# A change to a kernel

A Trainium2 kernel in raw Bass. Each change is traced through the code before it is run; then its result is given, and at the end why.

## The inputs

From the reference program:

~~~python
kernel_name = 'mk_gnn_resnorm_d2_gnn_r16_1a518b'
~~~

The reference program's inputs, by name, type and shape:

~~~text
x: float32 [6250, 128]
src: int32 [106250]
dst: int32 [106250]
edge_attr_32: float32 [106250, 32]
edge_type_2: int32 [106250]
edge_type_8: int32 [106250]
edge_weight: float32 [106250]
L0_gnn_Wq: float32 [128, 128]
L0_gnn_Wk: float32 [128, 128]
L0_gnn_Wv: float32 [128, 128]
L0_gnn_rel_q: float32 [2, 128]
L0_gnn_rel_k: float32 [2, 128]
L0_gnn_rel_v: float32 [2, 128]
L0_gnn_Wt: float32 [32, 128]
L0_gnn_bt: float32 [128]
L0_gnn_Wd1: float32 [2, 64]
L0_gnn_bd1: float32 [64]
L0_gnn_Wd2: float32 [64, 8]
L0_gnn_bd2: float32 [8]
L0_gnn_decay_scale: float32 [8]
L0_gnn_c_mag: float32 []
L0_gnn_hyp_beta: float32 [8]
L0_gnn_logit_alpha: float32 [8]
L0_gnn_Wo: float32 [128, 128]
L0_gnn_bo: float32 [128]
L0_gnn_g1: float32 [128]
L0_gnn_be1: float32 [128]
L0_gnn_g2: float32 [128]
L0_gnn_be2: float32 [128]
L0_gnn_Wf1: float32 [128, 512]
L0_gnn_bf1: float32 [512]
L0_gnn_Wf2: float32 [512, 128]
L0_gnn_bf2: float32 [128]
L1_gnn_task_embedding: float32 [128]
L1_gnn_W_src: float32 [128, 128]
L1_gnn_b_src: float32 [128]
L1_gnn_W_dst: float32 [128, 128]
L1_gnn_b_dst: float32 [128]
L1_gnn_edge_emb: float32 [8, 128]
L1_gnn_att: float32 [4, 32]
L1_gnn_W_out: float32 [128, 128]
L1_gnn_b_out: float32 [128]
L1_gnn_norm_w: float32 [128]
L1_gnn_norm_b: float32 [128]
L1_gnn_W_film: float32 [128, 256]
L1_gnn_b_film: float32 [256]
~~~

## The kernel

This version passes the check below. Parts that the changes do not touch are left out, as marked.

~~~python
import math
from contextlib import ExitStack
import numpy as np
import concourse.bass as bass
from concourse import mybir
F32 = mybir.dt.float32
BF16 = mybir.dt.bfloat16
I32 = mybir.dt.int32
ALU = mybir.AluOpType
ACT = mybir.ActivationFunctionType
AX = mybir.AxisListType
ET = mybir.EngineType
P = 128
D = 128
BN = 120
NT = P - BN
G = 16
QS = 4
GROUPS = 4
BIG = 1e30
H0, H1 = 8, 4
TE_ROWS = 32
HID = 64
FF = 512
R_FIRST, R_LAST = 120, 121
LQ = 8
RQ = 16
JN = 4
W0, W1 = D + H0, D + H1
R0 = 3 * D + H0
LQ0, RQ0, LAG0, NQN = 4, 12, 7, 2
class Mark:
    def __init__(self, sem, per, credit=0):
        self.sem, self.per, self.credit = sem, per, credit
    def at(self, g, k):
        return g * self.per + (self.credit + k)
class Chain:
    def __init__(self, eng, sem, base=0):
        self.eng, self.sem, self.base, self.n = eng, sem, base, 0
    def did(self, ins):
        self.n += 1
        ins.then_inc(self.sem, 1)
# ... lines 43 to 49 left out
def bc(ap, axis, n):
    a = ap.unsqueeze(axis)
    shape = list(a.shape)
    shape[axis] = n
    return a.broadcast_to(shape)
# ... lines 55 to 57 left out
        self.tiles = n_tiles
        self.nb = math.ceil(n_nodes / BN)
        self.nbp = math.ceil(self.nb / 6) * 6
        self.steps = math.ceil((n_tiles + self.nb - 1) / (GROUPS * G)) * GROUPS * G
# ... lines 62 to 64 left out
def program(nc, io, sz):
    with ExitStack() as ctx:
# ... lines 67 to 75 left out
        join_tiles(nc, k, H1, W1, LQ * QS, k.d_top1, k.d_bound1, k.acc1, "1")
        nodes1(nc, k)
class Kept:
    def __init__(self, nc, ctx, io, sz):
        self.io, self.sz = io, sz
# ... lines 81 to 90 stand in the diff
        self.index0 = sb("index0", [P, S], I32)
        self.entry = sb("entry", [P, sz.etiles])
        self.joinf = sb("joinf", [P, sz.joins])
        self.joins = sb("joins", [2, sz.joins], I32)
# ... lines 95 to 100 left out
        self.pair = sb("pair", [P, RQ0 * QS * R0])
        self.retired = []
        self.gathered0 = [ctx.enter_context(nc.semaphore(f"gathered0{u}")) for u in range(RQ0)]
        self.gathered = [ctx.enter_context(nc.semaphore(f"gathered{u}")) for u in range(RQ)]
        self.meta_in = ctx.enter_context(nc.semaphore("meta_in"))
# ... lines 106 to 112 stand in the diff
        self.d_type2 = dr("d_type2", (S, P), BF16)
        self.d_typef = dr("d_typef", (S, P))
        self.d_time = dr("d_time", (S, P))
        self.d_decay = dr("d_decay", (S // (LQ0 * QS), P, P))
        self.d_top0 = dr("d_top0", (S // (LQ0 * QS), P, 2))
        self.d_bound0 = dr("d_bound0", (S, 2, W0))
        self.d_table1 = dr("d_table1", (nbp * BN, W1))
        self.d_types1 = dr("d_types1", (NT, W1))
        self.d_node = dr("d_node", (S, P), BF16)
        self.d_type8 = dr("d_type8", (S, P), BF16)
        self.d_gate = dr("d_gate", (S, P + 1))
# ... lines 124 to 127 left out
        self.d_bound1 = dr("d_bound1", (S, 2, W1))
# ... lines 129 to 144 left out
    def sb(name, shape, dt=F32):
        return ctx.enter_context(nc.sbuf_tensor(f"{prefix}_{name}", shape, dt))
    def pb(name, shape, dt=F32):
        return ctx.enter_context(nc.psum_tensor(f"{prefix}_{name}", shape, dt))
    def sem(name):
        s = ctx.enter_context(nc.semaphore(f"{prefix}_{name}"))
        if retired is not None:
            retired.append(s.num)
        return s
# ... lines 154 to 167 left out
def row(ap):
    return ap.rearrange("(a n) -> a n", a=1)
def prepare(nc, k):
    io, sz = k.io, k.sz
    T, S, NB = sz.tiles, sz.steps, sz.nb
    C = S // P if S % P == 0 else S // P + 1
    with ExitStack() as ctx:
        sb, pb, sem = stage(nc, ctx, "pre", k.retired)
        cut = Carve(k.big)
# ... lines 177 to 188 left out
        stepno_i = sb("stepno_i", [P, C], I32)
        stepno = sb("stepno", [P, C])
        tno = sb("tno", [P, C])
        bno = sb("bno", [P, C])
        gsum = sb("gsum", [P, C])
# ... lines 194 to 199 stand in the diff
        rden = sb("rden", [P, 1])
        la = sb("la", [P, H0])
        beta = sb("beta", [P, H0])
        sig = sb("sig", [P, 3, H0])
        wd = sb("wd", [1, HID])
# ... lines 205 to 212 stand in the diff
            def _(sp):
                def load(dst, src):
                    sp.dma_start(dst, src).then_inc(loaded, 16)
                sp.wait_ge(ident, 2)
                load(ends_i[:, 0, :], io["first"].partition_broadcast(P))
                load(ends_i[:, 1, :], io["last"].partition_broadcast(P))
# ... lines 219 to 229 left out
                for src, dst in ((both_i[:, 0, :], k.d_sched[0]), (both_i[:, 1, :], k.d_sched[1])):
                    if full:
                        sp.dma_start(dst[0:full * P].rearrange("(c p) -> p c", p=P), src[:, 0:full],
                                     allow_slow_non_contiguous=True).then_inc(sched, 16)
                        n += 16
                    if rest:
                        sp.dma_start(dst[full * P:S].rearrange("(p c) -> p c", c=1), src[0:rest, full:full + 1],
                                     allow_slow_non_contiguous=True).then_inc(sched, 16)
                        n += 16
                sp.wait_ge(vdone, 4)
                for a in range(2):
# ... lines 241 to 246 stand in the diff
            def _(pl):
                nc.gpsimd.memset(k.iden[:, :], 0.0).then_inc(ident, 1)
                nc.gpsimd.iota(io_i[:, :], pattern=[[1, P]], base=0, channel_multiplier=0).then_inc(pool, 1)
                nc.gpsimd.iota(stepno_i[:, :], pattern=[[P, C]], base=0, channel_multiplier=1).then_inc(pool, 1)
                nc.gpsimd.memset(k.wd1[:, :], 0.0).then_inc(ident, 1)
                pl.wait_ge(ident, 2)
                nc.gpsimd.affine_select(out=k.iden[:, :], in_=k.iden[:, :], compare_op=ALU.not_equal, fill=1.0,
                                        base=0, pattern=[[-1, P]], channel_multiplier=1).then_inc(pool, 1)
                pl.wait_ge(vdone, 3)
                nc.gpsimd.partition_all_reduce(tall[:, :], tmax[:, :], P, bass.bass_isa.ReduceOp.max).then_inc(pool, 1)
            @block.scalar
            def _(act):
                act.wait_ge(loaded, 16 * n_loads)
                nc.scalar.activation(sig[:, 0, :], la[:, :], ACT.Exp, scale=-1.0).then_inc(act_s, 1)
            @block.vector
            def _(dve):
                v = Chain(dve, vec)
# ... lines 264 to 269 stand in the diff
                dve.wait_ge(loaded, 16 * n_loads)
                v(V.tensor_copy(ends[:, :, :], ends_i[:, :, :]))
# ... lines 272 to 306 left out
                v(V.tensor_tensor(trow[0:2, 0:D].rearrange("p (h d) -> p h d", h=H0),
                                  rq[:, :].rearrange("p (h d) -> p h d", h=H0),
                                  bc(k.heads[0:2, 2, :], 2, D // H0), ALU.mult))
                v(V.tensor_copy(typesf[:, :], types[:, :]))
                v(V.tensor_reduce(tmax[:, :], typesf[:, :], AX.X, ALU.max))
                dve.sem_inc(vdone, 2)
                dve.wait_ge(pool, 4)
                v(V.tensor_scalar(tall[:, :], tall[:, :], 1.0, 1.0, ALU.add, ALU.max))
# ... lines 315 to 320 stand in the diff
    S = sz.steps
    C = S // P
    NX = sz.joins
    with ExitStack() as ctx:
        sb, pb, sem = stage(nc, ctx, "er", k.retired)
        cut = Carve(k.big)
# ... lines 327 to 334 left out
        gate = cut([P, C, P + 1])
# ... lines 336 to 353 left out
        vec, edge_major, ent_out, rows_done, ends_in, sched2, out, sched2_out, turned, kept, numbered = (sem(m) for m in (
# ... lines 355 to 478 left out
def tables0(nc, k):
    io, sz = k.io, k.sz
    NBP, S = sz.nbp, sz.steps
    GS = LQ0 * QS
# ... lines 483 to 485 left out
    with ExitStack() as ctx:
        sb, pb, sem = stage(nc, ctx, "tab", k.retired)
        qm = k.qm
        cut = Carve(k.pair)
# ... lines 490 to 499 left out
        feat = [sb(f"feat{u}", [5, 2, QS * P]) for u in range(2)]
# ... lines 501 to 510 left out
        loaded, mlp_in, vec, toact, fract, tdone, prepared, scaled_w = (sem(m) for m in (
            "loaded", "mlp_in", "vec", "toact", "fract", "tdone", "prepared", "scaled_w"))
        feat_in = [sem(f"feat_in{u}") for u in range(2)]
# ... lines 514 to 529 left out
        def live(i, j):
            return i is not None or 0 <= j < NGR
        with nc.Block() as block:
# ... lines 533 to 655 left out
            def _(act):
                A = nc.scalar
# ... lines 658 to 688 left out
            def _(pe):
                M = nc.tensor.matmul
                def hidden_layer(i, j):
# ... lines 692 to 694 left out
                    for p in range(2):
                        last = M(p_h[p][:, :], k.wd1[:, :], feat[j % 2][:, p, :], start=True, stop=True)
                    last.then_inc(hidden, 1)
                def emit(i, j):
# ... lines 699 to 712 left out
                    for p in range(2):
                        for t in range(QS):
                            last = M(p_d[j % 2][:, 0:P], w2[:, p * QS + t, :], hid[j % 2][p][:, t * P:(t + 1) * P],
                                     start=(p == 0 and t == 0), stop=(p == 1 and t == QS - 1))
                    last.then_inc(raw, 1)
                pe.wait_ge(scaled_w, 1)
# ... lines 719 to 730 stand in the diff
    return v if i is None else i * (RQ0 * per) + v
def edges0(nc, k):
    io, sz = k.io, k.sz
    NBP, S, T = sz.nbp, sz.steps, sz.tiles
    W = W0
    NQUAD = S // QS
    HEAD = 2 * RQ0
    NITER = (NQUAD - HEAD - LAG0 - 4) // RQ0
# ... lines 739 to 757 stand in the diff
        far = sb("far", [P, H0, GS])
        scaled_l = sb("scaled_l", [P, P])
        fwd = sb("fwd", [P, P])
        top = [sb(f"top{u}", [P, P]) for u in range(3)]
        below = sb("below", [P, P])
        ext = sb("ext", [P, P])
        wbd = sb("wbd", [P, QS, D])
        p_t = pb("p_t", [P, QS, D])
        p_q = pb("p_q", [P, QS, D])
        p_m = [pb(f"p_m{u}", [P, QS, D]) for u in range(2)]
        p_r = [pb(f"p_r{u}", [P, 2, 256]) for u in range(2)]
        p_l = pb("p_l", [P, 512])
        p_e = pb("p_e", [P, 512])
        weights_in, ready, idx_in = sem("weights_in"), sem("ready"), sem("idx_in")
        node_in, group_in, top_out, bound_out = ([sem(f"{m}{u}") for u in range(3)] for m in (
            "node_in", "group_in", "top_out", "bound_out"))
        feat_in = [sem(f"feat_in{u}") for u in range(4)]
        rows_in = k.gathered0
        oht_built, times, queries, points = sem("oht_built"), sem("times"), sem("queries"), sem("points")
        multiplied, squared = sem("multiplied"), sem("squared")
        rooted, leveled, turned, maxed, exps = sem("rooted"), sem("leveled"), sem("turned"), sem("maxed"), sem("exps")
        back, spread, scaled, sums, evicted, added = (sem(m) for m in (
            "back", "spread", "scaled", "sums", "evicted", "added"))
        vec = sem("vec")
        def live(i, c):
            return i is not None or 0 <= c < NQUAD
# ... lines 784 to 786 left out
        def slot(i, c, ring, per):
            v = per * (c // ring + 1)
            return v if i is None else i * (RQ0 // ring * per) + v
        def quads(i, c0, emit):
# ... lines 791 to 798 left out
        with nc.Block() as block:
            @block.sync
            def _(sp):
                tiles = {}
                def load_group(i, c):
                    u = c // LQ0 % 3
# ... lines 805 to 812 stand in the diff
                    u = c // NQN % 3
                    if i is not None or c >= 3 * NQN:
                        sp.wait_ge(oht_built, nth0(i, c - 2 * NQN))
                    g = c // NQN if i is None else i * (RQ0 // NQN) + c // NQN
                    for d, a, b in ((k.d_node, 0, BN), (k.d_type2, BN, P)):
# ... lines 818 to 832 stand in the diff
                    if c % LQ0 == 0 and live(i, c + LQ0):
# ... lines 834 to 846 stand in the diff
                        sp.wait_ge(maxed, group(i, m, 1, 1))
                        sp.dma_start(k.d_top0.rearrange("g r k -> (g r) k")[bass.ds(group(i, m) * P, P), :], top[u][:, 0:P:P - 1],
                                     allow_slow_non_contiguous=True).then_inc(top_out[u], 16)
                sp.wait_ge(ready, 1)
                for t in range(QS):
                    sp.dma_start(wbd[t * TE_ROWS:(t + 1) * TE_ROWS, t, :], io["L0_gnn_Wt"]).then_inc(weights_in, 16)
                load_group(None, 0)
                for c in range(0, 4, NQN):
                    load_node(None, c)
# ... lines 856 to 866 stand in the diff
                    if c % LQ0 == 0:
                        pl.wait_ge(idx_in, group(i, c, 1, 1))
                    if i is not None or c >= RQ0:
                        pl.wait_ge(sums, nth0(i, c - RQ0 + 1, 2))
                    apart(pl, k.passed)
                    for t in range(QS):
                        nc.gpsimd.indirect_dma_start(
                            rows[:, c % RQ0 * QS + t, 0:3 * D], None, k.d_table0,
                            bass.IndirectOffsetOnAxis(ap=idx[c // LQ0 % 3][:, c % LQ0 * QS + t:c % LQ0 * QS + t + 1], axis=0))\
                            .then_inc(rows_in[c % RQ0], 16)
# ... lines 877 to 882 left out
            def _(dve):
# ... lines 884 to 888 left out
                def transposed_onehot(i, c):
# ... lines 890 to 895 left out
                    V.tensor_scalar(oht[c % 3][:, :], node[u][:, q:q + QS * P], k.part[:, :], None, ALU.is_equal)\
                        .then_inc(oht_built, 1)
                def emit(i, c):
# ... lines 899 to 902 left out
                    if live(i, a) and (a % 4 == 3 or a == 0):
                        count["blocks"] = load_steps(nc, k, ET.DVE, 1, nth0(i, a, QS), 4 if a % 4 == 3 else 3)
                    def add(t):
                        if not live(i, a):
                            return
                        if t == 0:
# ... lines 909 to 915 stand in the diff
                    m1 = c - 1 - LQ0
                    maxing = c % LQ0 == 1 and live(i, m1)
                    if live(i, c):
                        dve.wait_ge(rows_in[c % RQ0], slot(i, c, RQ0, 16 * QS))
                        dve.wait_ge(times, nth0(i, c + 1))
                        v.did(V.tensor_tensor(key, key, p_t[:, :, :], ALU.add))
                    add(0)
                    if live(i, c):
                        v.settle(but=1 if live(i, a) else 0)
                        dve.wait_ge(queries, nth0(i, c + 1))
# ... lines 926 to 936 left out
                    if live(i, w):
                        if i is not None or w >= 2:
                            dve.wait_ge(sums, nth0(i, w - 1, 2))
                        V.tensor_tensor(oh[w % 2][:, :, :], bc(k.iota[:, 0:R_LAST + 1], 1, QS),
                                        bc(k.code[:, bass.ds(nth0(i, w, QS), QS)], 2, R_LAST + 1), ALU.is_equal)
                    if leveling:
                        u = m // LQ0 % 3
                        dve.wait_ge(rooted, group(i, m, 1, 1))
                        v.did(V.tensor_tensor(far[:, :, :], bc(k.heads[:, 1, :], 2, GS), bc(dist[:, :], 1, H0), ALU.mult))
# ... lines 946 to 952 stand in the diff
                            dve.wait_ge(spread, group(i, w, 1, 1))
                        r = w % RQ0 * QS
                        val = rows[:, r:r + QS, 2 * D:3 * D].rearrange("p t (h d) -> p t h d", h=H0)
                        V.tensor_tensor(val, val, bc(rows[:, r:r + QS, 3 * D:R0], 3, D // H0), ALU.mult).then_inc(scaled, 1)
                    if leveling:
                        v.settle()
                        v.did(V.tensor_tensor(lg[u][:, :, :], lg[u][:, :, :], far[:, :, :], ALU.add))
                        v.settle()
# ... lines 961 to 974 stand in the diff
                        V.tensor_tensor(below[:, :], scaled_l[:, :], top[u][:, :], ALU.subtract).then_inc(maxed, 1)
                    v.settle()
                    if live(i, a):
                        dve.sem_inc(added, 1)
# ... lines 979 to 990 left out
            def _(act):
                A = nc.scalar
                def index(i, c):
                    if i is not None or c >= 3 * LQ0:
                        b = c - 2 * LQ0 - 1
                        act.wait_ge(rows_in[b % RQ0], slot(i, b, RQ0, 16 * QS))
                    A.copy(idx[c // LQ0 % 3][:, :], k.index0[:, bass.ds(nth0(i, c, QS), GS)]).then_inc(idx_in, 1)
                def emit(i, c):
                    w, m1 = c - LAG0 - 1, c - 3 - LQ0
                    if c % LQ0 == 1 and live(i, c - 1 + 2 * LQ0):
                        index(i, c - 1 + 2 * LQ0)
                    if c % LQ0 == 3 and live(i, m1):
                        act.wait_ge(back, group(i, m1, 1, 1))
                        r = m1 % RQ0 * QS
                        A.copy(rows[:, r:r + GS, 3 * D:R0], p_e[:, 0:P].rearrange("p (h t) -> p t h", h=H0)).then_inc(spread, 1)
# ... lines 1006 to 1017 stand in the diff
                            last = A.activation(p_m[c % 2][:, t, :], p_m[c % 2][:, t, :], ACT.Square,
                                                accum_out=d2[c // LQ0 % 3][:, c % LQ0 * QS + t:c % LQ0 * QS + t + 1])
                        last.then_inc(squared, 1)
                    if c % LQ0 == LQ0 - 1 and live(i, c):
                        act.wait_ge(squared, nth0(i, c + 1))
                        if i is not None or c >= LQ0:
                            act.wait_ge(leveled, group(i, c))
                        A.activation(dist[:, :], d2[c // LQ0 % 3][:, :], ACT.Sqrt).then_inc(rooted, 1)
                    if c % LQ0 == 1 and live(i, c - 1 - LQ0):
# ... lines 1027 to 1030 left out
                        A.activation(ext[:, :], below[:, :], ACT.Exp).then_inc(exps, 1)
# ... lines 1032 to 1035 left out
            def _(pe):
                M = nc.tensor.matmul
                held = {}
                pe.wait_ge(weights_in, 16 * QS)
# ... lines 1040 to 1052 stand in the diff
                    last.then_inc(queries, 1)
                    pe.wait_ge(rows_in[c % RQ0], slot(i, c, RQ0, 16 * QS))
                    if i is not None or c >= 2:
                        pe.wait_ge(squared, nth0(i, c - 1))
                    m = p_m[c % 2]
                    M(m[:, :, :], k.iden[:, :], rows[:, r:r + QS, D:2 * D], start=True, stop=False)
                    for t in range(QS):
                        last = M(m[:, t, :], oht[c % 3][:, t * P:(t + 1) * P], qm[:, bass.ds(of[t], 1), D:2 * D],
                                 start=False, stop=(t == QS - 1))
                    last.then_inc(points, 1)
                def emit(i, c):
                    w = c - LAG0 - 1
                    if live(i, w):
                        pe.wait_ge(scaled, nth0(i, w + 1))
                        for h in range(2):
                            if i is not None or w >= 1:
                                pe.wait_ge(evicted, nth0(i, w, 2, h - 1))
                            for t in range(2 * h, 2 * h + 2):
                                last = M(p_r[h][0:R_LAST + 1, t - 2 * h, 0:W], oh[w % 2][:, t, :],
                                         rows[:, w % RQ0 * QS + t, 2 * D:R0], start=True, stop=True)
                            last.then_inc(sums, 1)
                    if live(i, c + 1):
                        edge(i, c + 1)
# ... lines 1076 to 1083 stand in the diff
                        if i is not None or g >= LQ0:
                            pe.wait_ge(spread, group(i, g))
                        nc.tensor.transpose(p_e[:, 0:P], ext[:, :], k.iden[:, :]).then_inc(back, 1)
# ... lines 1087 to 1096 left out
def inverse_deviation(nc, k, sb, sem, st, tag):
    NBP = k.sz.nbp
    mu, rs, tmp = sb(f"mu{tag}", [BN, NBP]), sb(f"rs{tag}", [BN, NBP]), sb(f"dev{tag}", [BN, NBP])
    vec, root, var_ready = sem(f"dev_vec{tag}"), sem(f"dev_root{tag}"), sem(f"dev_var{tag}")
# ... lines 1101 to 1115 left out
def nodes0(nc, k):
    io, sz = k.io, k.sz
    NBP = sz.nbp
    NI = NBP // 2
    with ExitStack() as ctx:
        sb, pb, sem = stage(nc, ctx, "n0", k.retired)
# ... lines 1122 to 1143 left out
        p_t = [pb(f"p_t{u}", [P, P]) for u in range(2)]
        p_m = [pb(f"p_m{u}", [P, 512]) for u in range(2)]
        p_f = [pb(f"p_f{u}", [P, FF // P, BN]) for u in range(2)]
        loaded, vec, linear = sem("loaded"), sem("vec"), sem("linear")
# ... lines 1148 to 1392 left out
def nth(i, c, per=1, plus=0):
    v = c * per + plus
    return v if i is None else i * (RQ * per) + v
def edges1(nc, k):
    io, sz = k.io, k.sz
    NBP, S = sz.nbp, sz.steps
    W = W1
    NQUAD = S // QS
    HEAD = 2 * RQ
    NITER = (NQUAD - HEAD) // RQ - 1
    PER = RQ * 6 + RQ // LQ * 2
    with ExitStack() as ctx:
        sb, pb, sem = stage(nc, ctx, "e1", k.retired)
        xd = k.xd1
        acc = k.acc1
# ... lines 1408 to 1414 stand in the diff
        oht = [sb(f"oht{u}", [P, QS * P]) for u in range(4)]
        oh = [sb(f"oh{u}", [P, QS, R_LAST + 1]) for u in range(2)]
        prod = sb("prod", [P, QS, D])
        lg = [sb(f"lg{u}", [P, H1, LQ * QS]) for u in range(2)]
        fwd = sb("fwd", [P, P])
        top = [sb(f"top{u}", [P, P]) for u in range(2)]
# ... lines 1421 to 1423 left out
        p_r = [pb(f"p_r{u}", [P, 2, 256]) for u in range(2)]
        p_l = pb("p_l", [P, 512])[:, 0:P]
# ... lines 1426 to 1432 stand in the diff
        turned, maxed, exps, back, spread = sem("turned"), sem("maxed"), sem("exps"), sem("back"), sem("spread")
        sums, evicted, added = sem("sums"), sem("evicted"), sem("added")
        top_out, bound_out = [sem(f"top_out{u}") for u in range(2)], [sem(f"bound_out{u}") for u in range(2)]
        vec = sem("vec")
        LAG = LQ + 2
        def quads(i, c0, emit):
# ... lines 1439 to 1446 left out
        def live(i, c):
            return i is not None or 0 <= c < NQUAD
        with nc.Block() as block:
            @block.sync
            def _(sp):
                sp.dma_start(index1[:, :], k.d_index1).then_inc(index_in, 16)
                sp.dma_start(att[:, :], io["L1_gnn_att"].rearrange("h d -> (h d)").partition_broadcast(P)).then_inc(att_in, 16)
                def group_in(i, c):
# ... lines 1455 to 1487 stand in the diff
                    sp.wait_ge(top_out[u], 16 * (NQUAD // LQ // 2))
                    sp.wait_ge(bound_out[u], 16 * (half // 2))
            @block.gpsimd
            def _(pl):
                def gather(i, c):
                    if c % LQ == 0:
                        pl.wait_ge(idx_in, c // LQ + 1 if i is None else i * 2 + (c // LQ + 1))
                    if i is not None or c >= RQ:
                        pl.wait_ge(sums, nth(i, c - RQ + 1, 2))
                    apart(pl, k.passed)
                    for t in range(QS):
                        r = c % RQ * QS + t
                        nc.gpsimd.indirect_dma_start(
                            rows[:, r, :], None, k.d_table1,
                            bass.IndirectOffsetOnAxis(ap=idx[c // LQ % 2][:, c % LQ * QS + t:c % LQ * QS + t + 1], axis=0))\
                            .then_inc(rows_in[c % RQ], 16)
# ... lines 1504 to 1508 left out
            def _(dve):
                V = nc.vector
                v = Chain(dve, vec)
                for u in range(2):
                    v.did(V.memset(k.acc1[u], 0.0))
                dve.wait_ge(att_in, 16)
# ... lines 1515 to 1526 stand in the diff
                    w, a = c - LAG, c - LAG - 1
                    g_u = c // LQ % 2
                    v = Chain(dve, vec, counted["base"] if i is None else i * PER + counted["base"])
# ... lines 1530 to 1532 left out
                    if live(i, c):
                        dve.wait_ge(x_summed, nth(i, c + 1))
                        v.did(V.scalar_tensor_tensor(prod[:, :, :], p_x[c % 2][:, :, 0:D], 0.0, bc(att[:, :], 1, QS),
                                                     ALU.max, ALU.mult))
                    if live(i, w):
                        if i is not None or w >= 2:
                            dve.wait_ge(sums, nth(i, w - 1, 2))
# ... lines 1540 to 1555 left out
                    def add(t):
# ... lines 1557 to 1560 left out
                        to = acc[t % 2][:, bass.ds(counted["blocks"][(a - 1) % 4 * QS + t if a else t], 1), :]
# ... lines 1562 to 1605 left out
            def _(act):
                A = nc.scalar
# ... lines 1608 to 1613 left out
                def emit(i, c):
# ... lines 1615 to 1617 left out
                    if c % LQ == 1 and live(i, c - 1 - LQ):
# ... lines 1619 to 1621 left out
                        A.copy(rows[:, r0:r0 + LQ * QS, D:W], p_e[:, :].rearrange("p (h t) -> p t h", h=H1)).then_inc(spread, 1)
                    if live(i, w):
                        for h in range(2):
                            act.wait_ge(sums, nth(i, w, 2, h + 1))
                            if h == 0 and w % 4 == 0 and (i is not None or w >= 8):
                                act.wait_ge(added, nth(i, w - 4))
                                n = w // 8
# ... lines 1629 to 1634 stand in the diff
                            act.wait_ge(back, m // LQ if i is None else i * 2 + m // LQ)
                        A.activation(ext[:, :], below[:, :], ACT.Exp).then_inc(exps, 1)
                act.wait_ge(index_in, 16)
# ... lines 1638 to 1640 left out
            def _(pe):
                M = nc.tensor.matmul
                held = {}
                def edge(i, c):
# ... lines 1645 to 1652 left out
                    for h in range(2):
                        M(x[:, 2 * h:2 * h + 2, 0:W], k.iden[:, :], rows[:, r + 2 * h:r + 2 * h + 2, :], start=True, stop=False)
                        for t in range(2 * h, 2 * h + 2):
                            last = M(x[:, t, 0:W], oht[c % 4][:, t * P:(t + 1) * P],
                                     xd[:, bass.ds(held["blocks"][(c - 1) % 4 * QS + t if c else t], 1), :], start=False, stop=(t == 2 * h + 1))
                    last.then_inc(x_summed, 1)
                def emit(i, c):
# ... lines 1660 to 1672 left out
                    if live(i, w):
                        pe.wait_ge(scaled, nth(i, w + 1))
                        for h in range(2):
                            if i is not None or w >= 1:
                                pe.wait_ge(evicted, nth(i, w, 2, h - 1))
                            for t in range(2 * h, 2 * h + 2):
                                last = M(p_r[h][0:R_LAST + 1, t - 2 * h, 0:W], oh[w % 2][:, t, :],
# ... lines 1680 to 1683 left out
def load_joins(nc, k, eng, which, j, bound):
    _, vals = nc.values_load_multi_w_load_instructions(
        k.joins[which:which + 1, bass.ds(j * JN, JN)], engines=(eng,), min_val=0,
        max_val=bound - 1, skip_runtime_bounds_check_because="clamped where it is worked out")
    return vals
def join_tiles(nc, k, H, W, LS, d_top, d_bound, acc, tag):
    sz = k.sz
    S, TE = sz.steps, sz.etiles
    L = 2 * S
    NJ = sz.joins // JN
    with ExitStack() as ctx:
        sb, pb, sem = stage(nc, ctx, f"jt{tag}", k.retired)
        cut = Carve(k.pair)
        ids = cut([H, L])
        pen = cut([H, L])
        top = cut([H, L])
        gate = cut([H, L + 1])
        fwd = cut([H, L])
# ... lines 1702 to 1706 left out
        p_r = [pb(f"p_r{u}", [P, 2, 256]) for u in range(4)]
        ids_in, parts_in, vec, below, exps, turned, shared, built, sums, added = (sem(m) for m in (
            "ids_in", "parts_in", "vec", "below", "exps", "turned", "shared", "built", "sums", "added"))
# ... lines 1710 to 1789 left out
def nodes1(nc, k):
    io, sz = k.io, k.sz
    NBP = sz.nbp
    W = D + H1
    NI = NBP // 2
    with ExitStack() as ctx:
        sb, pb, sem = stage(nc, ctx, "n1", k.retired)
# ... lines 1797 to 1811 left out
        nb_ = sb("nb", [BN, D])
# ... lines 1813 to 1815 left out
        p_t = [pb(f"p_t{u}", [P, P]) for u in range(2)]
        p_m = [pb(f"p_m{u}", [P, 256]) for u in range(2)]
        loaded, vec, film_mm, th = sem("loaded"), sem("vec"), sem("film_mm"), sem("th")
# ... lines 1819 to 1950 left out
def kernel(**inputs):
# ... lines 1952 to 1957 left out
    tiles = -(-edges // P)
    pad = tiles * P - edges
    sz = Sizes(n, tiles)
# ... lines 1961 to 1965 left out
    attr = padded(_np.asarray(inputs["edge_attr_32"])).reshape(tiles, P, TE_ROWS)
    time = padded(_np.asarray(inputs["edge_weight"])).reshape(tiles, 1, P)
    x_pad = _np.concatenate([x, _np.zeros((sz.nbp * BN - n, D), x.dtype)])
    arrays = {
        "x": x_pad,
        "xT": x_pad.T,
        "first": dst[::P],
        "last": dst[P - 1::P],
# ... lines 1974 to 1980 stand in the diff
        arrays[name] = _np.asarray(inputs[name])
    nc = _bacc.Bacc("TRN2", target_bir_lowering=False, num_devices=1)
    io, feed = {}, {}
    for name, a in arrays.items():
        a = _np.ascontiguousarray(a)
        feed[f"in_{name}"] = a
        io[name] = nc.dram_tensor(f"in_{name}", a.shape, mybir.dt.from_np(a.dtype), kind="ExternalInput").ap()
# ... lines 1988 to 1991 left out
~~~

## The check

Each version is built for the chip and then run in the instruction-level simulator with its race detector on. The run must end, and the outputs must be finite and agree with the reference within bounds. A version can fail by a data race, a semaphore race, a deadlock, NaN or inf, wrong values, a read of memory that it has not written, or a refusal by the build. The simulator fills memory that was never written with NaN and refuses most reads of bytes that still belong to an earlier tile.

## Change 1, to the kernel above

~~~diff
--- before.py
+++ after.py
@@ -81,10 +81,11 @@
         S, nbp = sz.steps, sz.nbp
         def sb(name, shape, dt=F32):
             return ctx.enter_context(nc.sbuf_tensor(name, shape, dt))
-        self.tile_block = sb("tile_block", [2, S], I32)
+        self.tile_block = sb("tile_block", [4, S], I32)
         self.iden = sb("iden", [P, P])
         self.iota = sb("iota_f", [P, P])
         self.part = sb("part", [P, 1])
+        self.pick = sb("pick", [LQ0 * QS, P])
         self.wd1 = sb("wd1", [5, 2 * HID])
         self.heads = sb("heads", [P, 3, H0])
         self.code = sb("code", [P, S])
@@ -106,7 +107,7 @@
         self.passed = ctx.enter_context(nc.semaphore("passed"))
         def dr(name, shape, dt=F32):
             return nc.dram_tensor(name, shape, dt, kind="Internal").ap()
-        self.d_sched = dr("d_sched", (2, S), I32)
+        self.d_sched = dr("d_sched", (4, S), I32)
         self.d_typerows = dr("d_typerows", (NT, 256))
         self.d_table0 = dr("d_table0", (nbp * BN * 2, 3 * D))
         self.d_index1 = dr("d_index1", (P, S), I32)
@@ -194,6 +195,11 @@
         both_i = sb("both_i", [P, 2, C], I32)
         io_i = sb("io_i", [P, P], I32)
         types = cut([P, T], I32)
+        line_i = cut([1, S], I32)
+        line = cut([1, S])
+        place = cut([1, S])
+        place_i = cut([1, S], I32)
+        first_i = cut([1, S // QS], I32)
         typesf = cut([P, T])
         tmax = sb("tmax", [P, 1])
         tall = sb("tall", [P, 1])
@@ -205,8 +211,8 @@
         wd_out = sb("wd_out", [1, HID])
         rq = sb("rq", [2, D])
         trow = sb("trow", [NT, 2 * D])
-        loaded, ident, vec, vdone, pool, sched, late, act_s = (sem(n) for n in (
-            "loaded", "ident", "vec", "vdone", "pool", "sched", "late", "act"))
+        loaded, ident, vec, vdone, pool, sched, late, act_s, lined, placed, rows_out = (sem(n) for n in (
+            "loaded", "ident", "vec", "vdone", "pool", "sched", "late", "act", "lined", "placed", "rows_out"))
         n_loads = 11
         with nc.Block() as block:
             @block.sync
@@ -241,6 +247,12 @@
                     sp.dma_start(k.wd1[2 + a:3 + a, a * HID:(a + 1) * HID], wd_out[:, :]).then_inc(late, 16)
                 sp.dma_start(k.d_typerows, trow[:, :]).then_inc(late, 16)
                 sp.wait_ge(sched, n)
+                sp.dma_start(line_i[:, :], row(k.d_sched[0])).then_inc(lined, 16)
+                sp.wait_ge(placed, 1)
+                sp.dma_start(row(k.d_sched[2]), place_i[0:1, :]).then_inc(rows_out, 16)
+                sp.dma_start(row(k.d_sched[3, 0:S // QS]), first_i[:, :]).then_inc(rows_out, 16)
+                sp.dma_start(row(k.d_sched[3, S // QS:S]), line_i[0:1, S // QS:S]).then_inc(rows_out, 16)
+                sp.wait_ge(rows_out, 48)
                 sp.dma_start(k.tile_block[:, :], k.d_sched[:, :]).then_inc(late, 16)
                 sp.wait_ge(late, 4 * 16)
             @block.gpsimd
@@ -264,6 +276,8 @@
                 V = nc.vector
                 dve.wait_ge(pool, 3)
                 v(V.tensor_copy(k.iota[:, :], io_i[:, :]))
+                n_ = LQ0 * QS
+                v.did(V.tensor_copy(k.pick[:, :].rearrange("p (h t) -> p h t", t=n_), bc(k.iden[0:n_, 0:n_], 1, H0)))
                 v(V.tensor_copy(stepno[:, :], stepno_i[:, :]))
                 v(V.memset(zero[:, :], 0.0))
                 v(V.memset(trow[:, :], 0.0))
@@ -315,6 +329,14 @@
                 v(V.reciprocal(rden[:, :], tall[:, :]))
                 v(V.tensor_scalar(wd_out[:, :], wd[:, :], rden[0:1, :], None, ALU.mult))
                 dve.sem_inc(vdone, 1)
+                dve.wait_ge(lined, 16)
+                v(V.tensor_copy(line[:, :], line_i[:, :]))
+                of_quad = line[:, 0:S:QS]
+                v(V.tensor_tensor(place[:, :].rearrange("a (q t) -> a q t", t=QS), line[:, :].rearrange("a (q t) -> a q t", t=QS),
+                                  bc(of_quad, 2, QS), ALU.subtract))
+                v(V.tensor_copy(place_i[:, :], place[:, :]))
+                v(V.tensor_copy(first_i[:, :], of_quad))
+                dve.sem_inc(placed, 1)
         edge_rows(nc, k, both_i, bno[:, :])
 def edge_rows(nc, k, both_i, bno):
     io, sz = k.io, k.sz
@@ -719,12 +741,12 @@
                 hidden_layer(None, 0)
                 whole(pe, emit)
 def load_steps(nc, k, eng, which, s0, quads):
-    n = quads * QS
+    n = quads if which == 3 else quads * QS
     if type(s0) is int:
-        n = min(n, k.sz.steps - s0)
+        n = min(n, (k.sz.steps // QS if which == 3 else k.sz.steps) - s0)
     _, vals = nc.values_load_multi_w_load_instructions(
         k.tile_block[which:which + 1, bass.ds(s0, n)], engines=(eng,), min_val=0,
-        max_val=(k.sz.nb if which else k.sz.tiles) - 1, skip_runtime_bounds_check_because="clamped where it is worked out")
+        max_val=(k.sz.tiles, k.sz.nb, QS, k.sz.tiles)[which] - 1, skip_runtime_bounds_check_because="clamped where it is worked out")
     return vals
 def nth0(i, c, per=1, plus=0):
     v = c * per + plus
@@ -739,19 +761,18 @@
     TAIL = HEAD + NITER * RQ0
     PER = RQ0 * 7 + RQ0 // LQ0 * 5
     GS = LQ0 * QS
-    BQ = 1
     with ExitStack() as ctx:
         sb, pb, sem = stage(nc, ctx, "e0", k.retired)
         qm, acc = k.qm, k.acc0
         rows = Carve(k.pair)([P, RQ0 * QS, R0])
         node = [sb(f"node{u}", [P, NQN * QS * P], BF16) for u in range(3)]
-        gate = [sb(f"gate{u}", [P, P + 1]) for u in range(3)]
+        gate = [sb(f"gate{u}", [GS, P + 1]) for u in range(3)]
         decay = [sb(f"decay{u}", [P, P]) for u in range(3)]
         feat = [sb(f"feat{u}", [P, P]) for u in range(4)]
         idx = [sb(f"idx{u}", [P, GS], I32) for u in range(3)]
         oht = [sb(f"oht{u}", [P, QS * P]) for u in range(3)]
         oh = [sb(f"oh{u}", [P, QS, R_LAST + 1]) for u in range(2)]
-        bound = [sb(f"bound{u}", [P, BQ * QS, W]) for u in range(3)]
+        bound = [sb(f"bound{u}", [P, QS, W]) for u in range(3)]
         lg = [sb(f"lg{u}", [P, H0, GS]) for u in range(3)]
         d2 = [sb(f"d2{u}", [P, GS]) for u in range(3)]
         dist = sb("dist", [P, GS])
@@ -805,8 +826,7 @@
                     g = group(i, c)
                     if i is not None or c >= 3 * LQ0:
                         sp.wait_ge(maxed, group(i, c, 1, -2))
-                    for h in range(H0):
-                        sp.dma_start(gate[u][h * GS:(h + 1) * GS, :], k.d_gate[bass.ds(g * GS, GS), :]).then_inc(group_in[u], 16)
+                    sp.dma_start(gate[u][:, :], k.d_gate[bass.ds(g * GS, GS), :]).then_inc(group_in[u], 16)
                     sp.dma_start(decay[u][:, :], k.d_decay.rearrange("g r e -> (g r) e")[bass.ds(g * P, P), :])\
                         .then_inc(group_in[u], 16)
                 def load_node(i, c):
@@ -818,15 +838,13 @@
                         rows_of = d.rearrange("(g s) e -> g (s e)", s=NQN * QS)[bass.ds(g, 1), :]
                         sp.dma_start(node[u][a:b, :], rows_of.broadcast_to([b - a, NQN * QS * P])).then_inc(node_in[u], 16)
                 def load_feat(i, c):
-                    if c % 4 == 3 or c == 0:
-                        tiles["of"] = load_steps(nc, k, ET.SP, 0, nth0(i, c, QS), 4 if c % 4 == 3 else 3)
+                    if c % 12 == 3 or c == 0:
+                        tiles["of"] = load_steps(nc, k, ET.SP, 3, nth0(i, c), 12 if c else 3)
                     if i is not None or c >= 4:
                         sp.wait_ge(times, nth0(i, c - 3))
-                    for t in range(QS):
-                        j = ((c - 3) % 4 if c >= 3 else c) * QS + t
-                        sp.dma_start(feat[c % 4][t * TE_ROWS:(t + 1) * TE_ROWS, :],
-                                     io["edge_attr"][bass.ds(tiles["of"][j], 1), :, :].rearrange("a r e -> (a r) e"))\
-                            .then_inc(feat_in[c % 4], 16)
+                    j = (c - 3) % 12 if c >= 3 else c
+                    sp.dma_start(feat[c % 4][:, :], io["edge_attr"].rearrange("a r e -> (a r) e")[bass.ds(tiles["of"][j] * TE_ROWS, P), :])\
+                        .then_inc(feat_in[c % 4], 16)
                 def emit(i, c):
                     if c % NQN == 0 and live(i, c + 4):
                         load_node(i, c + 4)
@@ -834,13 +852,6 @@
                         load_group(i, c + LQ0)
                     if live(i, c + 3):
                         load_feat(i, c + 3)
-                    b = c - LAG0 - 2
-                    if b % BQ == BQ - 1 and live(i, b):
-                        u = b // BQ % 3
-                        sp.wait_ge(evicted, nth0(i, b + 1, 2))
-                        s0 = nth0(i, b - BQ + 1, QS)
-                        sp.dma_start(k.d_bound0[bass.ds(s0, BQ * QS), :, :].rearrange("s k w -> k s w"),
-                                     bound[u][R_FIRST:R_LAST + 1, :, :]).then_inc(bound_out[u], 16)
                     m = c - LQ0 - 2
                     if m % LQ0 == 0 and live(i, m):
                         u = m // LQ0 % 3
@@ -856,11 +867,10 @@
                 for c in range(3):
                     load_feat(None, c)
                 whole(sp, emit)
-                chunks = NQUAD // BQ
                 groups = NQUAD // LQ0
                 for u in range(3):
                     sp.wait_ge(top_out[u], 16 * ((groups - u + 2) // 3))
-                    sp.wait_ge(bound_out[u], 16 * ((chunks - u + 2) // 3))
+                    sp.wait_ge(bound_out[u], 16 * ((NQUAD - u + 2) // 3))
             @block.gpsimd
             def _(pl):
                 def gather(i, c):
@@ -909,7 +919,7 @@
                             dve.wait_ge(evicted, nth0(i, a + 1, 2))
                         to = acc[:, bass.ds(count["blocks"][((a - 3) % 4 if a >= 3 else a) * QS + t], 1), :]
                         v.settle(but=1 if live(i, c) and t < 3 else 0)
-                        last = V.tensor_tensor(to, to, bound[a // BQ % 3][0:BN, a % BQ * QS + t, :].unsqueeze(1), ALU.add)
+                        last = V.tensor_tensor(to, to, bound[a % 3][0:BN, t, :].unsqueeze(1), ALU.add)
                         v.did(last)
                     m = c - LQ0
                     leveling = c % LQ0 == 0 and live(i, m)
@@ -946,7 +956,7 @@
                     if maxing:
                         u = m1 // LQ0 % 3
                         dve.wait_ge(turned, group(i, m1, 1, 1))
-                        dve.wait_ge(group_in[u], slot(i, m1, RQ0, 16 * (H0 + 1)))
+                        dve.wait_ge(group_in[u], slot(i, m1, RQ0, 32))
                         v.did(V.tensor_tensor(scaled_l[:, :], p_l[:, 0:P], decay[u][:, :], ALU.mult))
                     if live(i, w):
                         if w % LQ0 == 0:
@@ -961,14 +971,14 @@
                         dve.sem_inc(leveled, 1)
                     if maxing:
                         v.settle()
-                        v.did(V.tensor_tensor_scan(fwd[:, :], gate[u][:, 0:P], scaled_l[:, :], -3 * BIG, ALU.add, ALU.max))
+                        v.did(V.tensor_tensor_scan(fwd[:, :], p_l[:, P:2 * P], scaled_l[:, :], -3 * BIG, ALU.add, ALU.max))
                     add(3)
                     if maxing:
                         v.settle()
                         n = m1 // LQ0 // 3
                         if i is not None or n >= 1:
                             dve.wait_ge(top_out[u], 16 * n if i is None else i * 16 + 16 * n)
-                        v(V.tensor_tensor_scan(top[u][:, ::-1], gate[u][:, 1:P + 1][:, ::-1], fwd[:, ::-1], -3 * BIG,
+                        v(V.tensor_tensor_scan(top[u][:, ::-1], p_l[:, P + 1:2 * P + 1][:, ::-1], fwd[:, ::-1], -3 * BIG,
                                                ALU.add, ALU.max))
                         if i is not None or m1 >= LQ0:
                             dve.wait_ge(exps, group(i, m1))
@@ -1006,12 +1016,15 @@
                     if live(i, w):
                         for h in range(2):
                             act.wait_ge(sums, nth0(i, w, 2, h + 1))
-                            if h == 0 and w % BQ == 0 and (i is not None or w >= 3 * BQ):
-                                act.wait_ge(added, nth0(i, w - 2 * BQ))
-                                n = w // BQ // 3
-                                act.wait_ge(bound_out[w // BQ % 3], 16 * n if i is None else i * (RQ0 // BQ // 3 * 16) + 16 * n)
-                            t = w % BQ * QS + 2 * h
-                            A.copy(bound[w // BQ % 3][0:R_LAST + 1, t:t + 2, :], p_r[h][0:R_LAST + 1, :, 0:W]).then_inc(evicted, 1)
+                            if h == 0 and (i is not None or w >= 3):
+                                act.wait_ge(added, nth0(i, w - 2))
+                                act.wait_ge(bound_out[w % 3], 16 * (w // 3) if i is None else i * (RQ0 // 3 * 16) + 16 * (w // 3))
+                            t = 2 * h
+                            A.copy(bound[w % 3][0:R_LAST + 1, t:t + 2, :], p_r[h][0:R_LAST + 1, :, 0:W]).then_inc(evicted, 1)
+                    if live(i, w):
+                        act.wait_ge(evicted, nth0(i, w + 1, 2))
+                        act.dma_start(k.d_bound0[bass.ds(nth0(i, w, QS), QS), :, :].rearrange("s k w -> k s w"),
+                                      bound[w % 3][R_FIRST:R_LAST + 1, :, :]).then_inc(bound_out[w % 3], 16)
                     if live(i, c):
                         act.wait_ge(points, nth0(i, c + 1))
                         for t in range(QS):
@@ -1040,13 +1053,16 @@
                 def edge(i, c):
                     if c % 4 == 1 or c == 0:
                         held["blocks"] = load_steps(nc, k, ET.PE, 1, nth0(i, c, QS), 4 if c else 1)
+                        held["places"] = load_steps(nc, k, ET.PE, 2, nth0(i, c, QS), 4 if c else 1)
+                    place = [held["places"][(c - 1) % 4 * QS + t if c else t] for t in range(QS)]
                     of = [held["blocks"][(c - 1) % 4 * QS + t if c else t] for t in range(QS)]
                     r = c % RQ0 * QS
                     pe.wait_ge(feat_in[c % 4], slot(i, c, 4, 16 * QS))
                     if i is not None or c >= 1:
                         pe.wait_ge(multiplied, nth0(i, c))
-                    M(p_t[:, :, :].rearrange("p t d -> p (t d)"), feat[c % 4][:, :], wbd[:, :, :].rearrange("p t d -> p (t d)"),
-                      start=True, stop=True).then_inc(times, 1)
+                    for t in range(QS):
+                        last = M(p_t[:, t, :], feat[c % 4][:, :], wbd[:, bass.ds(place[t], 1), :], start=True, stop=True)
+                    last.then_inc(times, 1)
                     pe.wait_ge(oht_built, nth0(i, c + 1))
                     for t in range(QS):
                         last = M(p_q[:, t, :], oht[c % 3][:, t * P:(t + 1) * P], qm[:, bass.ds(of[t], 1), 0:D], start=True, stop=True)
@@ -1076,8 +1092,10 @@
                     if c % LQ0 == 0 and live(i, c - LQ0):
                         g = c - LQ0
                         pe.wait_ge(leveled, group(i, g, 1, 1))
-                        nc.tensor.transpose(p_l[:, 0:P], lg[g // LQ0 % 3][:, :, :].rearrange("p h t -> p (h t)"), k.iden[:, :])\
-                            .then_inc(turned, 1)
+                        u = g // LQ0 % 3
+                        nc.tensor.transpose(p_l[:, 0:P], lg[u][:, :, :].rearrange("p h t -> p (h t)"), k.iden[:, :])
+                        pe.wait_ge(group_in[u], slot(i, g, RQ0, 32))
+                        M(p_l[:, P:2 * P + 1], k.pick[:, :], gate[u][:, :], start=True, stop=True).then_inc(turned, 1)
                     if c % LQ0 == 2 and live(i, c - 2 - LQ0):
                         g = c - 2 - LQ0
                         pe.wait_ge(exps, group(i, g, 1, 1))
@@ -1408,7 +1426,7 @@
         cut = Carve(k.pair)
         rows = cut([P, RQ * QS, W])
         bound = [cut([P, 4 * QS, W]) for u in range(2)]
-        node = [sb(f"node{u}", [P, LQ * QS * P], BF16) for u in range(2)]
+        node = [sb(f"node{u}", [P, NQN * QS * P], BF16) for u in range(4)]
         gate = [sb(f"gate{u}", [P, P + 1]) for u in range(2)]
         att = sb("att", [P, D])
         idx = [sb(f"idx{u}", [P, LQ * QS], I32) for u in range(2)]
@@ -1426,7 +1444,7 @@
         p_e = pb("p_e", [P, 512])[:, 0:P]
         index1 = cut([P, S], I32)
         att_in, index_in = sem("att_in"), sem("index_in")
-        idx_in, node_in = sem("idx_in"), [sem(f"node_in{u}") for u in range(2)]
+        idx_in, node_in = sem("idx_in"), [sem(f"node_in{u}") for u in range(4)]
         gate_in = [sem(f"gate_in{u}") for u in range(2)]
         rows_in = k.gathered
         oht_built, x_summed, x_read, scaled = sem("oht_built"), sem("x_summed"), sem("x_read"), sem("scaled")
@@ -1455,33 +1473,32 @@
                     u = c // LQ % 2
                     g = c // LQ if i is None else i * 2 + c // LQ
                     if i is not None or c >= 2 * LQ:
-                        sp.wait_ge(oht_built, nth(i, c - LQ))
-                    sp.dma_start(node[u][0:BN, :], k.d_node.rearrange("(g s) e -> g (s e)", s=LQ * QS)[bass.ds(g, 1), :]
-                                 .broadcast_to([BN, LQ * QS * P])).then_inc(node_in[u], 16)
-                    sp.dma_start(node[u][BN:P, :], k.d_type8.rearrange("(g s) e -> g (s e)", s=LQ * QS)[bass.ds(g, 1), :]
-                                 .broadcast_to([NT, LQ * QS * P])).then_inc(node_in[u], 16)
-                    if i is not None or c >= 2 * LQ:
                         sp.wait_ge(maxed, nth(i, c // LQ - 1) if i is None else i * 2 + (c // LQ - 1))
                     for h in range(H1):
                         sp.dma_start(gate[u][h * LQ * QS:(h + 1) * LQ * QS, :],
                                      k.d_gate[bass.ds(g * (LQ * QS), LQ * QS), :]).then_inc(gate_in[u], 16)
+                def node_in_(i, c):
+                    u = c // NQN % 4
+                    g = c // NQN if i is None else i * (RQ // NQN) + c // NQN
+                    if i is not None or c >= 4 * NQN:
+                        sp.wait_ge(oht_built, nth(i, c - 3 * NQN))
+                    for d, a, b in ((k.d_node, 0, BN), (k.d_type8, BN, P)):
+                        rows_of = d.rearrange("(g s) e -> g (s e)", s=NQN * QS)[bass.ds(g, 1), :]
+                        sp.dma_start(node[u][a:b, :], rows_of.broadcast_to([b - a, NQN * QS * P])).then_inc(node_in[u], 16)
                 def emit(i, c):
                     g = c // LQ if i is None else i * 2 + c // LQ
+                    if c % NQN == 0 and live(i, c + 3 * NQN):
+                        node_in_(i, c + 3 * NQN)
                     if c % LQ == 0 and live(i, c + LQ):
                         group_in(i, c + LQ)
-                    b = c - LAG
-                    if b % 4 == 3 and live(i, b):
-                        u = b // 4 % 2
-                        sp.wait_ge(evicted, nth(i, b + 1, 2))
-                        s0 = nth(i, b - 3, QS)
-                        sp.dma_start(k.d_bound1[bass.ds(s0, 4 * QS), :, :].rearrange("s k w -> k s w"),
-                                     bound[u][R_FIRST:R_LAST + 1, :, :]).then_inc(bound_out[u], 16)
                     if c % LQ == 3 and live(i, c - LQ):
                         u = (c // LQ - 1) % 2
                         sp.wait_ge(maxed, g)
                         sp.dma_start(k.d_top1.rearrange("g r k -> (g r) k")[bass.ds((g - 1) * P, P), :], top[u][:, 0:P:P - 1],
                                      allow_slow_non_contiguous=True).then_inc(top_out[u], 16)
                 group_in(None, 0)
+                for c in range(0, 3 * NQN, NQN):
+                    node_in_(None, c)
                 whole(sp, emit)
                 half = S // (4 * QS)
                 for u in range(2):
@@ -1515,12 +1532,13 @@
                 v(V.tensor_scalar(att[:, :], att[:, :], 0.8, None, ALU.mult))
                 pre = v.n
                 def transposed_onehot(i, c):
-                    u = c // LQ % 2
-                    if c % LQ == 0:
-                        dve.wait_ge(node_in[u], 32 * (c // LQ // 2 + 1) if i is None else i * 32 + 32 * (c // LQ // 2 + 1))
+                    u = c // NQN % 4
+                    if c % NQN == 0:
+                        n = 32 * (c // (4 * NQN) + 1)
+                        dve.wait_ge(node_in[u], n if i is None else i * (32 * RQ // (4 * NQN)) + n)
                     if i is not None or c >= 4:
                         dve.wait_ge(x_summed, nth(i, c - 3))
-                    q = c % LQ * QS * P
+                    q = c % NQN * QS * P
                     V.tensor_scalar(oht[c % 4][:, :], node[u][:, q:q + QS * P], k.part[:, :], None, ALU.is_equal).then_inc(oht_built, 1)
                 counted = {}
                 def emit(i, c):
@@ -1629,6 +1647,10 @@
                                 act.wait_ge(bound_out[w // 4 % 2], 16 * n if i is None else i * 32 + 16 * n)
                             t = w % 4 * QS + 2 * h
                             A.copy(bound[w // 4 % 2][0:R_LAST + 1, t:t + 2, :], p_r[h][0:R_LAST + 1, :, 0:W]).then_inc(evicted, 1)
+                        if w % 4 == 3:
+                            act.wait_ge(evicted, nth(i, w + 1, 2))
+                            act.dma_start(k.d_bound1[bass.ds(nth(i, w - 3, QS), 4 * QS), :, :].rearrange("s k w -> k s w"),
+                                          bound[w // 4 % 2][R_FIRST:R_LAST + 1, :, :]).then_inc(bound_out[w // 4 % 2], 16)
                     if c % LQ == 0 and live(i, m):
                         act.wait_ge(maxed, m // LQ + 1 if i is None else i * 2 + (m // LQ + 1))
                         if i is not None or m >= LQ:
@@ -1974,7 +1996,7 @@
         "type2": type2,
         "meta": _np.stack([padded(src).reshape(tiles, P), dst.reshape(tiles, P), type2.reshape(tiles, P),
                            type8.reshape(tiles, P), time.reshape(tiles, P).view(_np.int32)], axis=1).reshape(tiles, 5 * P),
-        "edge_attr": attr.transpose(0, 2, 1),
+        "edge_attr": _np.concatenate([attr.transpose(0, 2, 1), _np.zeros((QS - 1, TE_ROWS, P), attr.dtype)]),
         "c_mag": _np.asarray(inputs["L0_gnn_c_mag"]).reshape(1),
     }
     for name in _WEIGHTS:
~~~

### Trace

**Step 1. Inventory.**
- `Kept`: `tile_block` and `d_sched` go from 2 to 4 rows; new `pick` [32, 128].
- `prepare` buffers: `line_i`, `line`, `place`, `place_i`, `first_i`; semaphores `lined`, `placed`, `rows_out`.
- `prepare` SP and DVE: a round trip that fills `d_sched` rows 2 and 3 before `tile_block` is loaded; DVE builds `pick`.
- `load_steps`: `which == 3` indexes by quad; bounds by row.
- `edges0` buffers: `gate` becomes [32, 129]; `BQ` is gone.
- `edges0` SP: one gate DMA per group; one feature DMA per quad; the bound store leaves.
- `edges0` DVE: group wait becomes 32; scans read `p_l[:, P:2P+1]`.
- `edges0` ACT: stores `bound`, incrementing `bound_out`.
- `edges0` PE: loads `places`; four `p_t` matmuls with chosen `wbd` slices; a `pick` matmul into `p_l`.
- `edges1`: `node` ring of 4 with 2 quads each; bound store moves to ACT.
- Host: `edge_attr` padded by `QS - 1` = 3 tiles.

**Step 2. `prepare`.** SP waits `sched >= n`, then reads row 0 into `line_i`. DVE waits `lined >= 16`, forms `line`, `place`, `place_i`, `first_i`, then increments `placed`. SP waits `placed >= 1` and issues three DMAs of 16 each; `rows_out >= 48` is their full sum, so all have landed before `tile_block` is read. Row 3 is covered whole: `0:S // QS` from `first_i` and the rest from `line_i`. `late` still counts two `wd1`, one `typerows` and one `tile_block`, which is 64. That round trip is ordered.

**Step 3. `pick`.** It reads `k.iden[0:32, 0:32]`. Is the identity finished? `dve.wait_ge(pool, 3)` precedes it, and increment 4 needs `vdone >= 3`, which DVE has not reached. So 3 means both iotas and the `affine_select` have completed.

**Step 4. `load_steps` and places.** For SP, c = 0 loads 3 quads, and c = 3 loads 12, so `j = (c - 3) % 12` runs 0 to 11 for c = 3 to 14; c = 15 reloads. Near the tail `n` is clipped to `steps // QS - s0`. A first tile of at most tiles - 1 plus 3 more fits the padded array of tiles + 3. PE holds 16 blocks and 16 places; the register allowance is not printed.

**Step 5. Gate in `edges0`.** `load_group` issues two DMAs, 32 per use. PE and DVE wait `slot(i, m, RQ0, 32)`: group 0 gives 32 * (0 // 12 + 1) = 32, and c = 12 (again slot 0) gives 64. The producer total matches.

`pick` is 32 x 128 and `gate` 32 x 129, both starting at partition 0, so the output is 128 x 129 at columns 128 to 256 of the 512-column bank `p_l`. Could its `start=True` spoil the transpose in columns 0 to 127? The Trainium skill's PSUM page says such a matmul clears flag bits over the bank and leaves data alone; nothing later accumulates on the transpose. `turned` is on the later of the two PE instructions, and matmuls complete in order. Each scan has one PSUM input beside an SBUF one, within VectorE's limit.

**Step 6. Feature loads in `edges0`.** The old SP loop issued `QS` = 4 DMAs of 16, 64 per quad. Now one call ends
`.then_inc(feat_in[c % 4], 16)`.
The consumer in PE's `edge` is printed unchanged:
`pe.wait_ge(feat_in[c % 4], slot(i, c, 4, 16 * QS))`.
With `v = per * (c // ring + 1)`, c = 0 and `i` None give 64 * (0 // 4 + 1) = 64. Is the other 48 supplied elsewhere? The semaphores are made fresh as `feat_in = [sem(f"feat_in{u}") for u in range(4)]`, and the only printed increment is in `load_feat`. The `feat_in` in `tables0` is a separate stage's list.

**Step 7. Follow the values.** SP's prologue runs `load_feat` for c = 0, 1, 2, so `feat_in[0]`, `[1]`, `[2]` reach 16 each. `emit(None, 0)` loads c = 3, so `feat_in[3]` = 16. `emit(None, 1)` calls `load_feat(None, 4)`, whose guard is `sp.wait_ge(times, nth0(i, c - 3))`, that is `times >= 1`.
`times` is incremented only by the last `p_t` matmul of `edge`, after PE passes `feat_in[0] >= 64`. PE holds at 16 of 64, SP holds at `times` 0 of 1.

**Step 8. Can another engine release it?** DVE's quad 0 needs `times >= 1`. ACT needs `points >= 1`, which PE gives later in the same `edge`. GpSimd can fill its 12 quads of `rows`, then waits for `sums`. None touches `feat_in`. Even without the `times` guard, the fourth use would be needed to reach 64 once, so the counts can never keep pace.

**Step 9. Moved bound stores.** ACT in `edges0` waits `evicted >= 2(w + 1)` before its DMA, covering both copies. For w = 3, slot 0 needs `added >= 1` and `bound_out[0] >= 16`; both come from w = 0. SP's final wait for u = 0 is 16 * ((NQUAD + 2) // 3), equal to the uses of slot 0. In `edges1`, the store at `w % 4 == 3` waits `evicted` likewise.

**Step 10. `edges1` node ring.** For c = 8, slot 0 is rewritten after `oht_built >= 8 - 6 = 2`, when quads 0 and 1 are built. DVE waits 32 * (c // 8 + 1): 32 at c = 0, 64 at c = 8. The loop step is 32 * 16 // 8 = 64, two uses per 16 quads. These agree.

**Step 11. Weighing.** The preparation, gate, bound and node changes hold in the printed lines; space and register totals cannot be formed. The feature semaphore is the certain fault: 16 is produced where 64 is awaited, at the first quad of `edges0`, on every schedule. The forecast is that PE, SP and then every other engine stop there, before any wrong value can reach an output.

Verdict before the run: it deadlocks (chance of passing: 3 in 100).

### Result

The version deadlocked.

~~~text
DeadlockException: Deadlock detected!
simulate(): machine quiescent with 18 timeline(s) still parked — deadlock:
  Core 0: PE waits for SP, SP waits for PE.
  The program has branches, so an instruction said to be still to come may never run.
  Core 0: PE is stuck at I-27901 (FusedRegOps, just before kernel.py:1064): e0_feat_in0 (Sem191) is 16 and must be >= 64. SP I-1180 (DMACopy, kernel.py:846) would add 16, but comes 1 instruction after I-27564, where SP is stuck; 12 more instructions would add to it.
  Core 0: S
~~~

## Trying a fix

Steps 6 and 7 found this. The message's `e0_feat_in0` at 16 against 64 is PE's wait on quad 0; SP's parked I-27564 is likely the `times` wait before its fifth feature load. The wait must count one DMA per quad. The message is cut after "Core 0: S".

~~~diff
--- before.py
+++ after.py
@@ -1058,5 +1058,5 @@
                     of = [held["blocks"][(c - 1) % 4 * QS + t if c else t] for t in range(QS)]
                     r = c % RQ0 * QS
-                    pe.wait_ge(feat_in[c % 4], slot(i, c, 4, 16 * QS))
+                    pe.wait_ge(feat_in[c % 4], slot(i, c, 4, 16))
                     if i is not None or c >= 1:
                         pe.wait_ge(multiplied, nth0(i, c))
~~~

One DMA per use now gives 16, 32, 48 on each feature slot, and `slot` asks for the same, advancing 3 * 16 per loop step of 12 quads. The next load into a slot follows `times`, hence PE's wait, so no increment races. The build has already accepted space and registers. What remains is a hidden fault further on: the chosen `wbd` slices, the gate in `p_l`, or the ACT stores, none of which has run to the end. Their printed counts agree. Chance of passing: 85 in 100.

The patched version passed the check.

The run confirms that PE's wait for 16 per use clears the deadlock and that the version then passes; it was not run on a chip. The patch cures the fault: the wait still covers the whole merged DMA, adds no order and gives up no part of the change. The printed lines show no other consumer of these semaphores to mend. That the fifth load's `times` guard is I-27564 remains an inference.

## Why change 1 failed

A wait must ask for what its producers supply per use. That rule comes from the code's own counts; the Trainium skill's DMA page adds that only the full 16 means that all of a DMA's data has landed. Before the change four DMAs per quad matched `16 * QS`, and the `times` guard held back the next load of an entry until its last use had been multiplied. A chip would hang too (not run), because no other printed instruction increments this semaphore.

The trace in hindsight. The forecast was right. Step 6 decided it by setting production against the wait, and step 7 followed both engines to the reported cycle. The size 32 that steps 1, 3 and 5 give for `pick`, `gate` and the slice of `k.iden` is false: `LQ0 * QS` is 4 * 4 = 16, so `pick` is [16, 128], `gate` in `edges0` is [16, 129] and the slice is `k.iden[0:16, 0:16]`. The 128 x 129 output of step 5, its waits for 32 (two DMAs of 16) and the verdict do not depend on that size. One clause is also very likely false: step 8's "GpSimd can fill its 12 quads of `rows`". The gather of quad 8 waits on `idx_in` for its third group (`group` itself is left out), and ACT makes that copy by `index(i, c - 1 + 2 * LQ0)` at c = 1, after quad 0's `points` wait, which never passes. So GpSimd can likely fill only 8 quads, which has no bearing on the cycle. The patched version, which differs only in the PE wait, settles the open space and register totals of steps 4 and 11: the build takes them. It also supports steps 2, 9 and 10 and the counts and order of step 5 in the simulator, though not on the chip.

To carry over. When several DMAs that feed one semaphore are merged into one, recompute the per-use count in every consumer's wait. Here both of the gate's waits ask for 32 per use, while the feature wait kept `16 * QS`.
